# A change to a kernel

A Trainium2 kernel in raw Bass. Each change is traced through the code before it is run; then its result is given, and at the end why.

## The inputs

From the reference program:

~~~python
kernel_name = 'mk_conv_preact_d2_conv_nchw1024_r2_dc38d5'
_drawn_inputs = setup_inputs
def setup_inputs(seed: int=0):
    np.random.seed(seed)
    _w = jnp.asarray
    def _rec_inputs():
        import jax
        import jax.numpy as jnp
        _gk = jax.random.key(seed)
        x = -0.000125 + 0.9999 * jax.random.normal(jax.random.fold_in(_gk, 1), (8, 512, 32, 32), jnp.float32)
        return x
    x = _rec_inputs()
    def _L0_conv_setup():
        import jax, jax.numpy as jnp
        import numpy as np
        CS = 5
        PAD = CS // 2
        EPS = 1e-12
        key = jax.random.key(seed)
        k1, k2, k3 = jax.random.split(key, 3)
        B, C, H, W = (8, 512, 32, 32)
        OC, INC = (512, C + CS * CS)
        feature = jax.random.normal(k1, (B, C, H, W), dtype=jnp.float32)
        conv_w = jax.random.normal(k2, (OC, INC), dtype=jnp.float32) * 0.02
        conv_b = jax.random.normal(k3, (OC,), dtype=jnp.float32) * 0.02
        return {'feature': feature, 'conv_w': conv_w, 'conv_b': conv_b}
    _L0_conv_all = _L0_conv_setup()
    _L0_conv_in = {k: v for k, v in _L0_conv_all.items() if k in ('conv_w', 'conv_b')}
    del _L0_conv_all
    def _L1_conv_setup():
        import jax, jax.numpy as jnp
        import numpy as np
        K = 5
        PAD = K // 2
        EPS = 1e-12
        key = jax.random.key(seed)
        k1, k2, k3 = jax.random.split(key, 3)
        b, c, h, w = (8, 512, 32, 32)
        out_ch = 512
        feature = jax.random.normal(k1, (b, c, h, w), dtype=jnp.float32)
        conv_w = jax.random.normal(k2, (out_ch, c + K * K), dtype=jnp.float32) * 0.02
        conv_b = jax.random.normal(k3, (out_ch,), dtype=jnp.float32) * 0.02
        return {'feature': feature, 'conv_w': conv_w, 'conv_b': conv_b}
    _L1_conv_all = _L1_conv_setup()
    _L1_conv_in = {k: v for k, v in _L1_conv_all.items() if k in ('conv_w', 'conv_b')}
    del _L1_conv_all
    return {'x': x, 'L0_conv_conv_w': _L0_conv_in['conv_w'], 'L0_conv_conv_b': _L0_conv_in['conv_b'], 'L1_conv_conv_w': _L1_conv_in['conv_w'], 'L1_conv_conv_b': _L1_conv_in['conv_b']}
def setup_inputs(seed=0):
    import zlib
    import numpy as np
    out = dict(_drawn_inputs(seed))
    spreads = {}
    factors = {'L0_conv_conv_b': 4.569, 'L1_conv_conv_b': 4.788}
    for name, (base, spread) in spreads.items():
        noise = np.random.default_rng([zlib.crc32(name.encode()), seed]).standard_normal(out[name].shape)
        drawn = base * np.exp(spread * noise) if base else spread * noise
        out[name] = jnp.asarray(drawn.astype(out[name].dtype))
    for name, factor in factors.items():
        out[name] = (out[name] * factor).astype(out[name].dtype)
    return out
~~~

## The kernel

This version passes the check below. Parts that the changes do not touch are left out, as marked.

~~~python
from contextlib import ExitStack
import concourse.bass as bass
from concourse import mybir
ALU = mybir.AluOpType
ACT = mybir.ActivationFunctionType
AX = mybir.AxisListType
F32 = mybir.dt.float32
F16 = mybir.dt.float16
I32 = mybir.dt.int32
P = 128
HALF = 512
BATCHES, LAYERS = 8, 2
UNITS = BATCHES * LAYERS
LEAD = 2
RING = 4
V_SCALE = 256.0
W_SCALE = 1024.0
def unit_layer(u):
    if u <= LEAD:
        return 0
    return 1 if u % 2 or u > UNITS - LEAD - 2 else 0
def unit_batch(u):
    if u <= LEAD:
        return u
    if unit_layer(u) == 0:
        return (u + LEAD) // 2
    return (u - LEAD - 1) // 2 if u < UNITS - LEAD else u - BATCHES
ORDER = [(unit_layer(u), unit_batch(u)) for u in range(UNITS)]
assert sorted(ORDER) == [(l, b) for l in range(LAYERS) for b in range(BATCHES)]
def build(nc, x, w0, b0, w1, b1, out):
    B, C, HI, WI = x.shape
    PIX = HI * WI
    KT = C // P
    CI = w0.shape[1]
    S = 5
    R = S // 2
    NS = S * S
    GROUP = C // 32
    ROWS = P // WI
    BLOCKS = PIX // P
    BAND = (ROWS + 2 * R) * WI
    PAIRS = BLOCKS // 2
    REACH = 2 * R * WI + S
    CENTRE = R * WI + R
    SPAN = HALF // WI
    PW = WI + 2 * R
    PSZ = PW * (HI + 2 * R)
    BACK = 64
    NROWS = BACK + NS + 1
    MIR = (HI - 1) * PW + WI
    GPAD = 64
    GSZ = GPAD + BLOCKS * P * BAND + GPAD
    GROUPS = 2 * KT
    BN = 6
# ... lines 55 to 57 left out
    x_v = x.rearrange("b (t p) h w -> b p t (h w)", p=P)
    out_v = out.rearrange("b (t p) h w -> b p t (h w)", p=P)
    ctx = ExitStack()
    with ctx:
        def sb(name, shape, dt):
            return ctx.enter_context(nc.sbuf_tensor(name, shape, dt))
        def ps(name, shape, dt):
            return ctx.enter_context(nc.psum_tensor(name, shape, dt))
        def sem(name):
            return ctx.enter_context(nc.semaphore(name))
        band_dram = nc.dram_tensor("band_dram", (2, GSZ), F32)
        rows_dram = nc.dram_tensor("rows_dram", (2, (NS + 1) * PSZ), F32)
        xs = sb("xs", [P, RING, KT, PIX], F32)
        opnd = sb("opnd", [P, RING, 2, KT, PIX], F16)
        wh = sb("wh", [P, LAYERS, KT, C], F16)
        whh = sb("whh", [P, LAYERS, KT, C], F16)
        wl = sb("wl", [P, LAYERS, KT, C], F16)
        wvol = sb("wvol", [P, LAYERS, C], F16)
        vol = sb("vol", [P, PIX], F16)
        v2 = sb("v2", [P, 2, PIX], F32)
        band = sb("band", [P, PAIRS, HALF], F32)
        skew = sb("skew", [P, BLOCKS, REACH], F32)
        nbr = sb("nbr", [P, BLOCKS, NROWS], F32)
        rows = sb("rows", [NROWS, PSZ], F32)
        mirror = sb("mirror", [NS, HI * PW], F32)
        rn_far = sb("rn_far", [NS, HI * PW], F32)
        rn_own = sb("rn_own", [NS, HI * PW], F32)
        corr = sb("corr", [NS, PIX], F32)
        act_out = sb("act_out", [P, 2, HALF], F32)
        ident = sb("ident", [P, P], F32)
        avg = sb("avg", [P, P], F32)
# ... lines 89 to 103 left out
        wup = sb("wup", [P, LAYERS, KT], F32)
        wdown = sb("wdown", [P, LAYERS, KT], F32)
        bias = sb("bias", [P, LAYERS, KT], F32)
        w_raw = [opnd[:, RING - LAYERS + l, :, :, :].rearrange("p a t n -> p (a t n)").bitcast(F32)
                 [:, 0:KT * CI].rearrange("p (t n) -> p t n", t=KT) for l in range(LAYERS)]
        conv_ps = ps("conv_ps", [P, 4, HALF], F32)
        gram_ps = ps("gram_ps", [P, 2, HALF], F32)
        turn_ps = ps("turn_ps", [P, 2, HALF], F32)
        const_step = sem("const_step")
        pads_out = sem("pads_out")
        w_in = [sem(f"w_in{l}") for l in range(LAYERS)]
        x_in = [[sem(f"x_in{q}_{t}") for t in range(KT)] for q in range(2)]
        x_out = [sem(f"x_out{t}") for t in range(KT)]
        w_step = sem("w_step")
        w_scaled = sem("w_scaled")
        w_turned = sem("w_turned")
        w_high = sem("w_high")
        w_half = sem("w_half")
        w_low = sem("w_low")
# ... lines 123 to 129 left out
        gram = sem("gram")
        band_sb = sem("band_sb")
# ... lines 132 to 140 left out
        corr_step = sem("corr_step")
        vol_high = sem("vol_high")
        vol_low = sem("vol_low")
        conv = sem("conv")
        relu = sem("relu")
        x_sum = sem("x_sum")
        CONSTS = 11
        BN_STEPS = KT + KT + 2
        GN_STEPS = 11
        RN_STEPS = 8
        CORR_STEPS = 3
        W_STEPS = 5
        W_HIGHS = KT + 2
        W_LOWS = KT + 1
        def wait(eng, s, value):
            if not isinstance(value, int) or value > 0:
                eng.wait_ge(s, value)
        def ring_slot(b):
            return b % RING
        def slots(eng, step):
            for k in range(-1, UNITS + 1):
                step(k, k, 0)
        def valid(u):
            return 0 <= u < UNITS
        def w_turned_at(l, n):
            return conv_ps[:, n, :] if l == 0 and n < KT else gram_ps[:, n % 2, :]
        FIRST_AT = lambda k0: 0 if k0 == 1 else 2
        V2_ON_POOL = (0, 1)
        AFFINE_AT = lambda k0: 0 if k0 > 1 else FIRST_AT(k0)
        NORM_AT = lambda k0: {0: 4, 1: 1}.get(k0, 2)
        TURN_AT = lambda k0: 5 if k0 == 0 else 4
        HOLD = 1
        W_AT = 3
        block = ctx.enter_context(nc.Block())
        @block.sync
        def _(sp):
            def load(b, slot, q):
                for t in range(KT):
                    sp.dma_start(xs[:, slot, t, :], x_v[b, :, t, :]).then_inc(x_in[q][t], 16)
            def load_weights(l):
                sp.dma_start(w_raw[l], weights[l].rearrange("(t p) c -> p t c", p=P)).then_inc(w_in[l], 16)
                with nc.allow_non_contiguous_dma(reason="512 bias values, once"):
                    sp.dma_start(bias[:, l, :], biases[l].rearrange("(t p) -> p t", p=P)).then_inc(w_in[l], 16)
            load(0, 0, 0)
            load(1, 1, 1)
            for l in range(LAYERS):
                load_weights(l)
            sp.wait_ge(const_step, CONSTS)
            for q in range(2):
                sp.dma_start(band_dram[q:q + 1, 0:GPAD], rows[0:1, 0:GPAD]).then_inc(pads_out, 16)
                sp.dma_start(band_dram[q:q + 1, GSZ - GPAD:GSZ], rows[0:1, 0:GPAD]).then_inc(pads_out, 16)
            sp.wait_ge(pads_out, 64)
            sp.wait_ge(bn_step, BN_STEPS)
            load(2, 2, 0)
            def tile_out(k, k0, i, t):
                b = unit_batch(k0 - 1) + 2 * i
                sp.wait_ge(x_sum, GROUPS * (k - 1) + 2 * t + 2)
                sp.dma_start(out_v[b, :, t, :], xs[:, ring_slot(b), t, :]).then_inc(x_out[t], 16)
            def tile_in(k, k0, i, t):
                b_0 = unit_batch(k0 - 1)
                b = b_0 + 2 * i
                if b_0 + RING < BATCHES:
                    sp.wait_ge(x_out[t], 16 * (b + 1))
                    sp.dma_start(xs[:, ring_slot(b), t, :], x_v[b + RING, :, t, :]).then_inc(x_in[b_0 % 2][t], 16)
            def band_through_dram(k, q):
                for p in range(PAIRS):
                    sp.wait_ge(band_sb, PAIRS * k + p + 1)
                    dst = bass.AP(band_dram, q * GSZ + GPAD + 2 * p * P * BAND,
                                  [[BAND, P], [P * BAND, 2], [1, BAND]])
                    sp.dma_start(dst, band[:, p, :].rearrange("p (a n) -> p a n", a=2)).then_inc(band_out, 16)
                sp.wait_ge(band_out, 16 * PAIRS * (k + 1))
                src = bass.AP(band_dram, q * GSZ + GPAD - R, [[BAND + 1, P], [P * BAND, BLOCKS], [1, REACH]])
                sp.dma_start(skew[:, :, :], src).then_inc(skew_in, 16)
# ... lines 214 to 217 left out
                             rows[BACK:NROWS, :]).then_inc(rows_out, 16)
            def views_from_dram(k, q):
                sp.wait_ge(rows_out, 16 * (k + 1))
                base = q * (NS + 1) * PSZ
                sp.dma_start(mirror[:, 0:MIR],
                             bass.AP(rows_dram, base, [[S * PSZ + 1, S], [PSZ + PW, S], [1, MIR]])
                             ).then_inc(mirror_in, 16)
# ... lines 225 to 228 left out
                             bass.AP(rows_dram, base + NS * PSZ + R * PW + R, [[0, NS], [1, MIR]])
                             ).then_inc(mirror_in, 16)
            def step(k, k0, i):
                finished = valid(k0 - 1) and unit_layer(k0 - 1) == 1
                if valid(k0):
                    band_through_dram(k, k0 % 2)
                if k0 == 0:
                    sp.wait_ge(bn_step, 2 * BN_STEPS)
                    load(3, 3, 1)
                if finished:
                    tile_out(k, k0, i, 0)
                    tile_in(k, k0, i, 0)
                    tile_out(k, k0, i, 1)
                if valid(k0):
                    rows_to_dram(k, k0 % 2)
                if finished:
                    tile_in(k, k0, i, 1)
                if valid(k0):
                    views_from_dram(k, k0 % 2)
                if finished:
                    for t in range(2, KT):
                        tile_out(k, k0, i, t)
                    for t in range(2, KT):
                        tile_in(k, k0, i, t)
            slots(sp, step)
            for t in range(KT):
                sp.wait_ge(x_out[t], 16 * BATCHES)
        @block.gpsimd
        def _(pool):
# ... lines 258 to 270 left out
            pool.memset(rows[:, :], 0.0).then_inc(const_step, 1)
            pool.memset(band[:, 0, 0:R * WI], 0.0).then_inc(const_step, 1)
            pool.memset(band[:, PAIRS - 1, HALF - R * WI:HALF], 0.0).then_inc(const_step, 1)
            pool.memset(vol[:, :], 0.0).then_inc(const_step, 1)
            pool.memset(wvol[:, :, :], 0.0).then_inc(const_step, 1)
            pool.memset(nbr[:, :, NS:BACK], 0.0).then_inc(const_step, 1)
            def scaled_weights(l):
                pool.wait_ge(w_step, W_STEPS * (l + 1))
                for m in range(KT):
                    last = pool.tensor_scalar(w_raw[l][:, m, :], w_raw[l][:, m, :], wup[:, l, m:m + 1], W_SCALE,
                                              ALU.mult, ALU.mult)
                last.then_inc(w_scaled, 1)
            def half_weights(l):
                for t in range(KT):
                    pool.wait_ge(w_high, W_HIGHS * l + t + 1)
                    pool.tensor_scalar(whh[:, l, t, :], wh[:, l, t, :], 0.5, 1.0, ALU.mult, ALU.mult
                                       ).then_inc(w_half, 1)
            def correlation(k):
                own = rows[0:NS, :].rearrange("s (h w) -> s h w", w=PW)[:, R:R + HI, R:R + WI]
                mir, far, near = (a[:, :].rearrange("s (h w) -> s h w", w=PW)[:, :, 0:WI]
                                  for a in (mirror, rn_far, rn_own))
                dst = corr[:, :].rearrange("s (h w) -> s h w", w=WI)
                pool.wait_ge(mirror_in, 48 * (k + 1))
                pool.wait_ge(rows_v, k + 1)
                pool.wait_ge(rows_a, k + 1)
                pool.tensor_tensor(mir, mir, near, ALU.mult).then_inc(corr_step, 1)
                wait(pool, vol_low, k)
                wait(pool, vol_high, 2 * k)
                pool.tensor_tensor(dst, own, far, ALU.mult).then_inc(corr_step, 1)
                pool.wait_ge(corr_step, CORR_STEPS * k + 2)
                pool.tensor_tensor(dst, dst, mir, ALU.add).then_inc(corr_step, 1)
            def double_tiles(u):
                pool.wait_ge(gn_step, GN_STEPS * (u + 1))
                for t in range(KT):
                    wait(pool, low, KT * u + t - 1)
                    pool.tensor_scalar(v2[:, t % 2, :], xs[:, ring_slot(unit_batch(u)), t, :],
                                       affine[:, 1, 0, t:t + 1], affine[:, 1, 1, t:t + 1], ALU.mult, ALU.add
                                       ).then_inc(twice, 1)
            def step(k, k0, i):
                if k0 == 0:
                    scaled_weights(0)
                if k0 + 1 in V2_ON_POOL:
                    double_tiles(k0 + 1)
                if k0 == 0:
                    half_weights(0)
                if valid(k0):
                    correlation(k)
                if k0 == 0:
                    scaled_weights(1)
                    half_weights(1)
            slots(pool, step)
        @block.tensor
        def _(pe):
# ... lines 324 to 329 left out
            def turn_weights(l, n):
                pe.wait_ge(w_scaled, l + 1)
                bank = w_turned_at(l, n)
                if l == 0 and n == KT:
                    pe.wait_ge(band_sb, PAIRS * 2)
                if l == 1:
                    pe.wait_ge(w_low, W_LOWS + max(n - 1, 0))
                for m in range(KT):
                    cols = slice(n * P, (n + 1) * P) if n < KT else slice(C, CI)
                    last = pe.transpose(bank[0:cols.stop - cols.start, m * P:(m + 1) * P],
                                        w_raw[l][:, m, cols], ident[:, :])
                last.then_inc(w_turned, 1)
            def channels(u, slot, l, g):
                m, n = g // 2, g % 2
                wait(pe, relu, GROUPS * u + g - 3)
                for t in range(KT):
                    for w, part in ((wh, 0), (wl, 0), (whh, 1)):
                        pe.matmul(conv_ps[:, g % 4, :], w[:, l, t, m * P:(m + 1) * P],
                                  opnd[:, slot, part, t, n * HALF:(n + 1) * HALF],
                                  start=(t == 0 and w is wh), stop=False)
            def volume(l, g):
                m, n = g // 2, g % 2
                pe.matmul(conv_ps[:, g % 4, :], wvol[0:96, l, m * P:(m + 1) * P],
                          vol[0:96, n * HALF:(n + 1) * HALF], start=False, stop=True).then_inc(conv, 1)
            def step(k, k0, i):
                if valid(k0):
                    slot = k0 % RING
                    pe.wait_ge(high, KT * (k + 1))
                    pe.wait_ge(low, KT * (k + 1))
                    if k0 == 2:
                        pe.wait_ge(w_low, W_LOWS * LAYERS)
                    for p in range(PAIRS):
                        wait(pe, band_sb, PAIRS * k + p - 1)
                        for j in range(2 * p, 2 * p + 2):
# ... lines 364 to 371 left out
                                                     start=(t == 0 and part == 0),
                                                     stop=(t == KT - 1 and part == 1))
                        last.then_inc(gram, 1)
                u0 = k0 - 1
                if valid(u0):
                    u = k - 1
                    l = unit_layer(u0)
                    slot = u0 % RING
                for g in range(GROUPS):
                    if valid(k0 + 1) and g == (1 if k0 == 1 else 2):
                        average(k + 1)
                    if k0 == 0 and g == 3:
                        for n in range(KT):
                            turn_weights(0, n)
                    if k0 == 1 and g == 1:
                        turn_weights(0, KT)
                    if k0 == 1 and g >= W_AT:
                        turn_weights(1, g - W_AT)
                    if valid(k0) and g == TURN_AT(k0):
                        pe.wait_ge(rn_step, RN_STEPS * (k + 1))
# ... lines 392 to 394 left out
                            last = pe.transpose(turn_ps[0:NROWS, j * P // HALF, j * P % HALF:j * P % HALF + P],
                                                nbr[:, j, :], ident[:, :])
                        last.then_inc(turned, 1)
                    if not valid(u0):
                        continue
                    if u0 in (0, LEAD + 1) and g == 0:
                        pe.wait_ge(w_half, KT * (l + 1))
                        pe.wait_ge(w_low, W_LOWS * l + KT)
                    channels(u, slot, l, g)
                    hold = 3 if u0 == UNITS - 1 else HOLD
                    if u0 in (0, LEAD + 1) and g == hold:
                        pe.wait_ge(w_low, W_LOWS * (l + 1))
                    if g == hold:
                        pe.wait_ge(vol_high, 2 * (u + 1))
                        pe.wait_ge(vol_low, u + 1)
                        for h in range(hold):
                            volume(l, h)
                    if g >= hold:
                        volume(l, g)
            slots(pe, step)
        @block.scalar
        def _(act):
            act.wait_ge(const_step, CONSTS)
            act.activation(carrier[:, 8:9], ident[:, 0:1], ACT.Sqrt)
            def high_weights(l, n):
                act.wait_ge(w_turned, (KT + 1) * l + n + 1)
                if n < KT:
                    act.activation(wh[:, l, n, :], w_turned_at(l, n), ACT.Copy).then_inc(w_high, 1)
                    return
                for at in (0, 32):
                    act.activation(wvol[at:at + NS, l, :], w_turned_at(l, n)[0:NS, :], ACT.Copy
                                   ).then_inc(w_high, 1)
            def norm_tile(u, u0, i, t):
                xt = xs[:, ring_slot(unit_batch(u0) + 2 * i), t, :]
                act.activation(opnd[:, u0 % RING, 0, t, :], xt, ACT.Identity, bias=affine[:, 0, 1, t:t + 1],
                               scale=affine[:, 0, 0, t:t + 1]).then_inc(high, 1)
            def volume_high(u):
                act.wait_ge(corr_step, CORR_STEPS * (u + 1))
                wait(act, conv, GROUPS * u)
                for at in (0, 64):
                    act.activation(vol[at:at + NS, :], corr[:, :], ACT.Copy, scale=V_SCALE / 2
                                   ).then_inc(vol_high, 1)
            def step(k, k0, i):
                u0, u = k0 - 1, k - 1
                for p in range(PAIRS):
                    if valid(k0):
                        act.wait_ge(gram, PAIRS * k + p + 1)
                        if p == 0:
                            wait(act, band_out, 16 * PAIRS * k)
                        a = R * WI if p == 0 else 0
                        z = HALF - (R * WI if p == PAIRS - 1 else 0)
                        act.activation(band[:, p, a:z], gram_ps[:, p % 2, a:z], ACT.Copy).then_inc(band_sb, 1)
                if valid(u0):
                    volume_high(u)
                if k0 == 1:
                    high_weights(0, KT)
                for g in range(GROUPS):
                    if k0 == 1 and g >= W_AT:
                        high_weights(1, g - W_AT)
                    if g == FIRST_AT(k0) and valid(k0 + 1):
                        act.wait_ge(gn_step, GN_STEPS * (k + 1) + 4)
# ... lines 456 to 460 left out
                    if 0 <= t < KT and valid(k0 + 1):
                        if t == 0:
                            act.wait_ge(gn_step, GN_STEPS * (k + 2))
                        if k0 in (1, 2):
                            act.wait_ge(w_turned, (KT + 1) * k0)
                        norm_tile(k + 1, k0 + 1, i, t)
                    if k0 == 0 and g == 7:
                        for n in range(KT):
                            high_weights(0, n)
                    if g == TURN_AT(k0) and valid(k0):
                        act.wait_ge(turned, k + 1)
# ... lines 472 to 485 left out
        def _(dve):
            dve.wait_ge(const_step, CONSTS)
            def carry_dve(at):
                dve.memset(carrier[:, at:at + 1], 0.0)
            def unit_stats(k, k0, i):
                u, u0 = k + 1, k0 + 1
                b_0 = unit_batch(u0)
                slot = ring_slot(b_0 + 2 * i)
                base = BN_STEPS * u
                if unit_layer(u0) == 1:
                    wait(dve, x_sum, GROUPS * (u - 2))
                    if not isinstance(u, int):
                        carry_dve(KT)
                for t in range(KT):
                    if unit_layer(u0) == 0:
                        dve.wait_ge(x_in[b_0 % 2][t], 16 * (b_0 // 2 + 1 + i))
                        if not isinstance(u, int):
                            carry_dve(t)
                    for h in range(2):
                        last = dve.bn_stats(stats[:, t, h, :], xs[:, slot, t, h * HALF:(h + 1) * HALF])
                    last.then_inc(bn_step, 1)
                if k0 >= 0:
                    dve.wait_ge(group_avg, u)
                wait(dve, bn_step, base + KT)
                if not isinstance(u, int):
                    carry_dve(KT + 1)
                for t in range(KT):
                    dve.bn_aggr(mv[:, t, :], stats[:, t, :, :].rearrange("p h s -> p (h s)")).then_inc(bn_step, 1)
                dve.wait_ge(bn_step, base + 2 * KT)
                dve.tensor_tensor(gtmp[:, :], mv[:, :, 0], mv[:, :, 0], ALU.mult).then_inc(bn_step, 1)
                dve.wait_ge(bn_step, base + 2 * KT + 1)
                dve.tensor_tensor(mv[:, :, 1], mv[:, :, 1], gtmp[:, :], ALU.add).then_inc(bn_step, 1)
                if valid(k0 - 1):
                    volume_low(k)
            def unit_affine(k, k0):
                u = k + 1
                base = GN_STEPS * u
# ... lines 523 to 548 left out
            def low_tile(k, k0, i, t):
                u, slot = k + 1, (k0 + 1) % RING
                dve.wait_ge(gn_step, GN_STEPS * (k + 2))
                if k0 + 1 not in V2_ON_POOL:
                    wait(dve, low, KT * u + t - 1)
                    dve.tensor_scalar(v2[:, t % 2, :], xs[:, ring_slot(unit_batch(k0 + 1) + 2 * i), t, :],
                                      affine[:, 1, 0, t:t + 1], affine[:, 1, 1, t:t + 1], ALU.mult, ALU.add
                                      ).then_inc(twice, 1)
                dve.wait_ge(high, KT * u + t + 1)
                dve.wait_ge(twice, KT * u + t + 1)
                dve.scalar_tensor_tensor(out=opnd[:, slot, 1, t, :], in0=opnd[:, slot, 0, t, :], scalar=-2.0,
                                         in1=v2[:, t % 2, :], op0=ALU.mult, op1=ALU.add).then_inc(low, 1)
            def volume_low(k):
                u = k - 1
                dve.wait_ge(vol_high, 2 * u + 1)
                dve.scalar_tensor_tensor(out=vol[32:32 + NS, :], in0=corr[:, :], scalar=V_SCALE / 2,
                                         in1=vol[0:NS, :], op0=ALU.mult, op1=ALU.subtract).then_inc(vol_low, 1)
            def norms(k):
                base = RN_STEPS * k
                dve.wait_ge(skew_in, 16 * (k + 1))
# ... lines 569 to 614 left out
            def low_weights(l, n):
                if n < KT:
                    dve.wait_ge(w_high, W_HIGHS * l + n + 1)
                    dve.tensor_tensor(wl[:, l, n, :], w_turned_at(l, n), wh[:, l, n, :], ALU.subtract
                                      ).then_inc(w_low, 1)
                    return
                dve.wait_ge(w_high, W_HIGHS * (l + 1))
                dve.tensor_tensor(wvol[64:64 + NS, l, :], w_turned_at(l, n)[0:NS, :], wvol[0:NS, l, :],
                                  ALU.subtract).then_inc(w_low, 1)
            def step(k, k0, i):
                u0, u = k0 - 1, k - 1
                if valid(k0 + 1):
                    unit_stats(k, k0, i)
                elif valid(u0):
                    volume_low(k)
                if k0 == 0:
                    scale_weights(0)
                if k0 == 1:
                    low_weights(0, KT)
                for g in range(GROUPS):
                    if k0 == 1 and g >= W_AT:
                        low_weights(1, g - W_AT)
                    if g == AFFINE_AT(k0) and valid(k0 + 1):
                        unit_affine(k, k0)
# ... lines 639 to 644 left out
                    if 0 <= t < KT and valid(k0 + 1):
                        low_tile(k, k0, i, t)
                    if k0 == 0 and g == 7:
                        for n in range(KT):
                            low_weights(0, n)
                        scale_weights(1)
                    if k0 != 0 and g == TURN_AT(k0) and valid(k0):
                        first_rows(k)
                    if valid(u0):
                        m, n = g // 2, g % 2
                        xt = xs[:, ring_slot(unit_batch(u0) + 2 * i), m, n * HALF:(n + 1) * HALF]
                        dve.wait_ge(relu, GROUPS * u + g + 1)
                        dve.tensor_tensor(xt, xt, act_out[:, g % 2, :], ALU.add).then_inc(x_sum, 1)
            slots(dve, step)
_INS = ['x', 'L0_conv_conv_w', 'L0_conv_conv_b', 'L1_conv_conv_w', 'L1_conv_conv_b']
def kernel(**inputs):
    import numpy as _np
    import concourse.bacc as _bacc
    from concourse import mybir as _mybir
    from concourse.bass_utils import run_bass_kernel_spmd as _run
    nc = _bacc.Bacc("TRN2", target_bir_lowering=False, num_devices=1)
    arrays, args = {}, []
    for name in _INS:
        a = _np.ascontiguousarray(inputs[name])
        arrays[f"in_{name}_dram"] = a
        args.append(nc.dram_tensor(f"in_{name}_dram", a.shape, _mybir.dt.from_np(a.dtype), kind="ExternalInput").ap())
    x = arrays["in_x_dram"]
    out = nc.dram_tensor("out_0_dram", x.shape, _mybir.dt.from_np(x.dtype), kind="ExternalOutput").ap()
# ... lines 673 to 676 left out
~~~

## The check

Each version is built for the chip and then run in the instruction-level simulator with its race detector on. The run must end, and the outputs must be finite and agree with the reference within bounds. A version can fail by a data race, a semaphore race, a deadlock, NaN or inf, wrong values, a read of memory that it has not written, or a refusal by the build. The simulator fills memory that was never written with NaN and refuses most reads of bytes that still belong to an earlier tile.

## Change 1, to the kernel above

~~~diff
--- before.py
+++ after.py
@@ -11,20 +11,16 @@
 HALF = 512
 BATCHES, LAYERS = 8, 2
 UNITS = BATCHES * LAYERS
-LEAD = 2
+TEAM = 4
+LAG = 2
 RING = 4
+XRING = 5
 V_SCALE = 256.0
 W_SCALE = 1024.0
 def unit_layer(u):
-    if u <= LEAD:
-        return 0
-    return 1 if u % 2 or u > UNITS - LEAD - 2 else 0
+    return u // TEAM % LAYERS
 def unit_batch(u):
-    if u <= LEAD:
-        return u
-    if unit_layer(u) == 0:
-        return (u + LEAD) // 2
-    return (u - LEAD - 1) // 2 if u < UNITS - LEAD else u - BATCHES
+    return u // (LAYERS * TEAM) * TEAM + u % TEAM
 ORDER = [(unit_layer(u), unit_batch(u)) for u in range(UNITS)]
 assert sorted(ORDER) == [(l, b) for l in range(LAYERS) for b in range(BATCHES)]
 def build(nc, x, w0, b0, w1, b1, out):
@@ -45,7 +41,7 @@
     SPAN = HALF // WI
     PW = WI + 2 * R
     PSZ = PW * (HI + 2 * R)
-    BACK = 64
+    BACK = 32
     NROWS = BACK + NS + 1
     MIR = (HI - 1) * PW + WI
     GPAD = 64
@@ -67,13 +63,13 @@
             return ctx.enter_context(nc.semaphore(name))
         band_dram = nc.dram_tensor("band_dram", (2, GSZ), F32)
         rows_dram = nc.dram_tensor("rows_dram", (2, (NS + 1) * PSZ), F32)
-        xs = sb("xs", [P, RING, KT, PIX], F32)
+        xs = sb("xs", [P, XRING, KT, PIX], F32)
         opnd = sb("opnd", [P, RING, 2, KT, PIX], F16)
         wh = sb("wh", [P, LAYERS, KT, C], F16)
         whh = sb("whh", [P, LAYERS, KT, C], F16)
         wl = sb("wl", [P, LAYERS, KT, C], F16)
         wvol = sb("wvol", [P, LAYERS, C], F16)
-        vol = sb("vol", [P, PIX], F16)
+        vol = sb("vol", [P, 2, PIX], F16)
         v2 = sb("v2", [P, 2, PIX], F32)
         band = sb("band", [P, PAIRS, HALF], F32)
         skew = sb("skew", [P, BLOCKS, REACH], F32)
@@ -82,7 +78,6 @@
         mirror = sb("mirror", [NS, HI * PW], F32)
         rn_far = sb("rn_far", [NS, HI * PW], F32)
         rn_own = sb("rn_own", [NS, HI * PW], F32)
-        corr = sb("corr", [NS, PIX], F32)
         act_out = sb("act_out", [P, 2, HALF], F32)
         ident = sb("ident", [P, P], F32)
         avg = sb("avg", [P, P], F32)
@@ -104,15 +99,16 @@
         wup = sb("wup", [P, LAYERS, KT], F32)
         wdown = sb("wdown", [P, LAYERS, KT], F32)
         bias = sb("bias", [P, LAYERS, KT], F32)
-        w_raw = [opnd[:, RING - LAYERS + l, :, :, :].rearrange("p a t n -> p (a t n)").bitcast(F32)
-                 [:, 0:KT * CI].rearrange("p (t n) -> p t n", t=KT) for l in range(LAYERS)]
+        w_raw = [a[:, 0:KT * CI].rearrange("p (t n) -> p t n", t=KT) for a in (
+            opnd[:, RING - 1, :, :, :].rearrange("p a t n -> p (a t n)").bitcast(F32),
+            xs[:, XRING - 1, :, :].rearrange("p t n -> p (t n)"))]
         conv_ps = ps("conv_ps", [P, 4, HALF], F32)
         gram_ps = ps("gram_ps", [P, 2, HALF], F32)
         turn_ps = ps("turn_ps", [P, 2, HALF], F32)
         const_step = sem("const_step")
         pads_out = sem("pads_out")
         w_in = [sem(f"w_in{l}") for l in range(LAYERS)]
-        x_in = [[sem(f"x_in{q}_{t}") for t in range(KT)] for q in range(2)]
+        x_in = [[sem(f"x_in{q}_{t}") for t in range(KT)] for q in range(XRING)]
         x_out = [sem(f"x_out{t}") for t in range(KT)]
         w_step = sem("w_step")
         w_scaled = sem("w_scaled")
@@ -156,12 +152,16 @@
             if not isinstance(value, int) or value > 0:
                 eng.wait_ge(s, value)
         def ring_slot(b):
-            return b % RING
+            return b % XRING
         def slots(eng, step):
-            for k in range(-1, UNITS + 1):
+            for k in range(-1, UNITS + LAG):
                 step(k, k, 0)
         def valid(u):
             return 0 <= u < UNITS
+        def corr():
+            return rn_far[:, :].rearrange("s (h w) -> s h w", w=PW)[:, :, 0:WI]
+        def image(a):
+            return a.rearrange("p (h w) -> p h w", w=WI)
         def w_turned_at(l, n):
             return conv_ps[:, n, :] if l == 0 and n < KT else gram_ps[:, n % 2, :]
         FIRST_AT = lambda k0: 0 if k0 == 1 else 2
@@ -171,18 +171,19 @@
         TURN_AT = lambda k0: 5 if k0 == 0 else 4
         HOLD = 1
         W_AT = 3
+        W1_SLOT = 3
         block = ctx.enter_context(nc.Block())
         @block.sync
         def _(sp):
-            def load(b, slot, q):
+            def load(b):
                 for t in range(KT):
-                    sp.dma_start(xs[:, slot, t, :], x_v[b, :, t, :]).then_inc(x_in[q][t], 16)
+                    sp.dma_start(xs[:, ring_slot(b), t, :], x_v[b, :, t, :]).then_inc(x_in[ring_slot(b)][t], 16)
             def load_weights(l):
                 sp.dma_start(w_raw[l], weights[l].rearrange("(t p) c -> p t c", p=P)).then_inc(w_in[l], 16)
                 with nc.allow_non_contiguous_dma(reason="512 bias values, once"):
                     sp.dma_start(bias[:, l, :], biases[l].rearrange("(t p) -> p t", p=P)).then_inc(w_in[l], 16)
-            load(0, 0, 0)
-            load(1, 1, 1)
+            load(0)
+            load(1)
             for l in range(LAYERS):
                 load_weights(l)
             sp.wait_ge(const_step, CONSTS)
@@ -191,17 +192,16 @@
                 sp.dma_start(band_dram[q:q + 1, GSZ - GPAD:GSZ], rows[0:1, 0:GPAD]).then_inc(pads_out, 16)
             sp.wait_ge(pads_out, 64)
             sp.wait_ge(bn_step, BN_STEPS)
-            load(2, 2, 0)
-            def tile_out(k, k0, i, t):
-                b = unit_batch(k0 - 1) + 2 * i
-                sp.wait_ge(x_sum, GROUPS * (k - 1) + 2 * t + 2)
+            load(2)
+            def tile_out(u, t):
+                b = unit_batch(u)
+                sp.wait_ge(x_sum, GROUPS * u + 2 * t + 2)
                 sp.dma_start(out_v[b, :, t, :], xs[:, ring_slot(b), t, :]).then_inc(x_out[t], 16)
-            def tile_in(k, k0, i, t):
-                b_0 = unit_batch(k0 - 1)
-                b = b_0 + 2 * i
-                if b_0 + RING < BATCHES:
-                    sp.wait_ge(x_out[t], 16 * (b + 1))
-                    sp.dma_start(xs[:, ring_slot(b), t, :], x_v[b + RING, :, t, :]).then_inc(x_in[b_0 % 2][t], 16)
+            def tile_in(u, t):
+                b = unit_batch(u) + XRING
+                if b < BATCHES:
+                    sp.wait_ge(x_out[t], 16 * (b - XRING + 1))
+                    sp.dma_start(xs[:, ring_slot(b), t, :], x_v[b, :, t, :]).then_inc(x_in[ring_slot(b)][t], 16)
             def band_through_dram(k, q):
                 for p in range(PAIRS):
                     sp.wait_ge(band_sb, PAIRS * k + p + 1)
@@ -218,6 +218,8 @@
                              rows[BACK:NROWS, :]).then_inc(rows_out, 16)
             def views_from_dram(k, q):
                 sp.wait_ge(rows_out, 16 * (k + 1))
+                wait(sp, vol_high, 2 * k)
+                wait(sp, vol_low, k)
                 base = q * (NS + 1) * PSZ
                 sp.dma_start(mirror[:, 0:MIR],
                              bass.AP(rows_dram, base, [[S * PSZ + 1, S], [PSZ + PW, S], [1, MIR]])
@@ -229,27 +231,29 @@
                              bass.AP(rows_dram, base + NS * PSZ + R * PW + R, [[0, NS], [1, MIR]])
                              ).then_inc(mirror_in, 16)
             def step(k, k0, i):
-                finished = valid(k0 - 1) and unit_layer(k0 - 1) == 1
+                u = k0 - LAG
+                finished = valid(u) and unit_layer(u) == 1
+                left = valid(u - 1) and unit_layer(u - 1) == 1
                 if valid(k0):
                     band_through_dram(k, k0 % 2)
                 if k0 == 0:
                     sp.wait_ge(bn_step, 2 * BN_STEPS)
-                    load(3, 3, 1)
+                    load(3)
+                if k0 == TEAM:
+                    sp.wait_ge(w_turned, LAYERS * (KT + 1))
+                    load(4)
+                if left:
+                    for t in range(KT):
+                        tile_in(u - 1, t)
                 if finished:
-                    tile_out(k, k0, i, 0)
-                    tile_in(k, k0, i, 0)
-                    tile_out(k, k0, i, 1)
+                    tile_out(u, 0)
+                    tile_out(u, 1)
                 if valid(k0):
                     rows_to_dram(k, k0 % 2)
-                if finished:
-                    tile_in(k, k0, i, 1)
-                if valid(k0):
                     views_from_dram(k, k0 % 2)
                 if finished:
                     for t in range(2, KT):
-                        tile_out(k, k0, i, t)
-                    for t in range(2, KT):
-                        tile_in(k, k0, i, t)
+                        tile_out(u, t)
             slots(sp, step)
             for t in range(KT):
                 sp.wait_ge(x_out[t], 16 * BATCHES)
@@ -271,7 +275,7 @@
             pool.memset(rows[:, :], 0.0).then_inc(const_step, 1)
             pool.memset(band[:, 0, 0:R * WI], 0.0).then_inc(const_step, 1)
             pool.memset(band[:, PAIRS - 1, HALF - R * WI:HALF], 0.0).then_inc(const_step, 1)
-            pool.memset(vol[:, :], 0.0).then_inc(const_step, 1)
+            pool.memset(vol[:, :, :], 0.0).then_inc(const_step, 1)
             pool.memset(wvol[:, :, :], 0.0).then_inc(const_step, 1)
             pool.memset(nbr[:, :, NS:BACK], 0.0).then_inc(const_step, 1)
             def scaled_weights(l):
@@ -289,16 +293,13 @@
                 own = rows[0:NS, :].rearrange("s (h w) -> s h w", w=PW)[:, R:R + HI, R:R + WI]
                 mir, far, near = (a[:, :].rearrange("s (h w) -> s h w", w=PW)[:, :, 0:WI]
                                   for a in (mirror, rn_far, rn_own))
-                dst = corr[:, :].rearrange("s (h w) -> s h w", w=WI)
                 pool.wait_ge(mirror_in, 48 * (k + 1))
                 pool.wait_ge(rows_v, k + 1)
                 pool.wait_ge(rows_a, k + 1)
                 pool.tensor_tensor(mir, mir, near, ALU.mult).then_inc(corr_step, 1)
-                wait(pool, vol_low, k)
-                wait(pool, vol_high, 2 * k)
-                pool.tensor_tensor(dst, own, far, ALU.mult).then_inc(corr_step, 1)
+                pool.tensor_tensor(far, own, far, ALU.mult).then_inc(corr_step, 1)
                 pool.wait_ge(corr_step, CORR_STEPS * k + 2)
-                pool.tensor_tensor(dst, dst, mir, ALU.add).then_inc(corr_step, 1)
+                pool.tensor_tensor(far, far, mir, ALU.add).then_inc(corr_step, 1)
             def double_tiles(u):
                 pool.wait_ge(gn_step, GN_STEPS * (u + 1))
                 for t in range(KT):
@@ -313,11 +314,12 @@
                     double_tiles(k0 + 1)
                 if k0 == 0:
                     half_weights(0)
+                if k0 == W1_SLOT:
+                    half_weights(1)
                 if valid(k0):
                     correlation(k)
-                if k0 == 0:
+                if k0 == W1_SLOT - 1:
                     scaled_weights(1)
-                    half_weights(1)
             slots(pool, step)
         @block.tensor
         def _(pe):
@@ -331,7 +333,7 @@
                 pe.wait_ge(w_scaled, l + 1)
                 bank = w_turned_at(l, n)
                 if l == 0 and n == KT:
-                    pe.wait_ge(band_sb, PAIRS * 2)
+                    pe.wait_ge(band_sb, PAIRS)
                 if l == 1:
                     pe.wait_ge(w_low, W_LOWS + max(n - 1, 0))
                 for m in range(KT):
@@ -347,17 +349,17 @@
                         pe.matmul(conv_ps[:, g % 4, :], w[:, l, t, m * P:(m + 1) * P],
                                   opnd[:, slot, part, t, n * HALF:(n + 1) * HALF],
                                   start=(t == 0 and w is wh), stop=False)
-            def volume(l, g):
+            def volume(u, l, g):
                 m, n = g // 2, g % 2
                 pe.matmul(conv_ps[:, g % 4, :], wvol[0:96, l, m * P:(m + 1) * P],
-                          vol[0:96, n * HALF:(n + 1) * HALF], start=False, stop=True).then_inc(conv, 1)
+                          vol[0:96, u % 2, n * HALF:(n + 1) * HALF], start=False, stop=True).then_inc(conv, 1)
             def step(k, k0, i):
                 if valid(k0):
                     slot = k0 % RING
                     pe.wait_ge(high, KT * (k + 1))
                     pe.wait_ge(low, KT * (k + 1))
-                    if k0 == 2:
-                        pe.wait_ge(w_low, W_LOWS * LAYERS)
+                    if k0 in (1, W1_SLOT + 1):
+                        pe.wait_ge(w_low, W_LOWS * (1 if k0 == 1 else LAYERS))
                     for p in range(PAIRS):
                         wait(pe, band_sb, PAIRS * k + p - 1)
                         for j in range(2 * p, 2 * p + 2):
@@ -372,20 +374,22 @@
                                                      start=(t == 0 and part == 0),
                                                      stop=(t == KT - 1 and part == 1))
                         last.then_inc(gram, 1)
-                u0 = k0 - 1
-                if valid(u0):
-                    u = k - 1
-                    l = unit_layer(u0)
-                    slot = u0 % RING
+                u = k0 - LAG
+                if valid(u):
+                    l = unit_layer(u)
+                    slot = u % RING
                 for g in range(GROUPS):
-                    if valid(k0 + 1) and g == (1 if k0 == 1 else 2):
+                    if valid(k0 + 1) and g == 2:
                         average(k + 1)
                     if k0 == 0 and g == 3:
-                        for n in range(KT):
+                        for n in range(KT + 1):
                             turn_weights(0, n)
-                    if k0 == 1 and g == 1:
-                        turn_weights(0, KT)
-                    if k0 == 1 and g >= W_AT:
+                    if k0 == 0 and g == 7:
+                        pe.wait_ge(w_half, KT)
+                        pe.wait_ge(w_low, KT)
+                        for h in range(4):
+                            channels(0, 0, 0, h)
+                    if k0 == W1_SLOT and g >= W_AT:
                         turn_weights(1, g - W_AT)
                     if valid(k0) and g == TURN_AT(k0):
                         pe.wait_ge(rn_step, RN_STEPS * (k + 1))
@@ -395,22 +399,19 @@
                             last = pe.transpose(turn_ps[0:NROWS, j * P // HALF, j * P % HALF:j * P % HALF + P],
                                                 nbr[:, j, :], ident[:, :])
                         last.then_inc(turned, 1)
-                    if not valid(u0):
+                    if not valid(u):
                         continue
-                    if u0 in (0, LEAD + 1) and g == 0:
-                        pe.wait_ge(w_half, KT * (l + 1))
-                        pe.wait_ge(w_low, W_LOWS * l + KT)
-                    channels(u, slot, l, g)
-                    hold = 3 if u0 == UNITS - 1 else HOLD
-                    if u0 in (0, LEAD + 1) and g == hold:
-                        pe.wait_ge(w_low, W_LOWS * (l + 1))
-                    if g == hold:
+                    if u == TEAM and g == 0:
+                        pe.wait_ge(w_half, KT * LAYERS)
+                        pe.wait_ge(w_low, W_LOWS * LAYERS)
+                    if g == 0:
                         pe.wait_ge(vol_high, 2 * (u + 1))
                         pe.wait_ge(vol_low, u + 1)
-                        for h in range(hold):
-                            volume(l, h)
-                    if g >= hold:
-                        volume(l, g)
+                    if u == 0 and g == 0:
+                        pe.wait_ge(w_low, W_LOWS)
+                    if u > 0 or g >= 4:
+                        channels(u, slot, l, g)
+                    volume(u, l, g)
             slots(pe, step)
         @block.scalar
         def _(act):
@@ -425,17 +426,17 @@
                     act.activation(wvol[at:at + NS, l, :], w_turned_at(l, n)[0:NS, :], ACT.Copy
                                    ).then_inc(w_high, 1)
             def norm_tile(u, u0, i, t):
-                xt = xs[:, ring_slot(unit_batch(u0) + 2 * i), t, :]
+                xt = xs[:, ring_slot(unit_batch(u0)), t, :]
                 act.activation(opnd[:, u0 % RING, 0, t, :], xt, ACT.Identity, bias=affine[:, 0, 1, t:t + 1],
                                scale=affine[:, 0, 0, t:t + 1]).then_inc(high, 1)
             def volume_high(u):
                 act.wait_ge(corr_step, CORR_STEPS * (u + 1))
-                wait(act, conv, GROUPS * u)
+                wait(act, conv, GROUPS * (u - 1))
                 for at in (0, 64):
-                    act.activation(vol[at:at + NS, :], corr[:, :], ACT.Copy, scale=V_SCALE / 2
+                    act.activation(image(vol[at:at + NS, u % 2, :]), corr(), ACT.Copy, scale=V_SCALE / 2
                                    ).then_inc(vol_high, 1)
             def step(k, k0, i):
-                u0, u = k0 - 1, k - 1
+                u0 = u = k0 - LAG
                 for p in range(PAIRS):
                     if valid(k0):
                         act.wait_ge(gram, PAIRS * k + p + 1)
@@ -444,12 +445,10 @@
                         a = R * WI if p == 0 else 0
                         z = HALF - (R * WI if p == PAIRS - 1 else 0)
                         act.activation(band[:, p, a:z], gram_ps[:, p % 2, a:z], ACT.Copy).then_inc(band_sb, 1)
-                if valid(u0):
-                    volume_high(u)
-                if k0 == 1:
-                    high_weights(0, KT)
+                if valid(k0 - 1):
+                    volume_high(k0 - 1)
                 for g in range(GROUPS):
-                    if k0 == 1 and g >= W_AT:
+                    if k0 == W1_SLOT and g >= W_AT:
                         high_weights(1, g - W_AT)
                     if g == FIRST_AT(k0) and valid(k0 + 1):
                         act.wait_ge(gn_step, GN_STEPS * (k + 1) + 4)
@@ -461,11 +460,11 @@
                     if 0 <= t < KT and valid(k0 + 1):
                         if t == 0:
                             act.wait_ge(gn_step, GN_STEPS * (k + 2))
-                        if k0 in (1, 2):
-                            act.wait_ge(w_turned, (KT + 1) * k0)
+                        if k0 + 1 == RING - 1:
+                            act.wait_ge(w_turned, KT + 1)
                         norm_tile(k + 1, k0 + 1, i, t)
                     if k0 == 0 and g == 7:
-                        for n in range(KT):
+                        for n in range(KT + 1):
                             high_weights(0, n)
                     if g == TURN_AT(k0) and valid(k0):
                         act.wait_ge(turned, k + 1)
@@ -490,25 +489,19 @@
             def unit_stats(k, k0, i):
                 u, u0 = k + 1, k0 + 1
                 b_0 = unit_batch(u0)
-                slot = ring_slot(b_0 + 2 * i)
+                slot = ring_slot(b_0)
                 base = BN_STEPS * u
                 if unit_layer(u0) == 1:
-                    wait(dve, x_sum, GROUPS * (u - 2))
-                    if not isinstance(u, int):
-                        carry_dve(KT)
+                    wait(dve, x_sum, GROUPS * (u - TEAM + 1))
                 for t in range(KT):
                     if unit_layer(u0) == 0:
-                        dve.wait_ge(x_in[b_0 % 2][t], 16 * (b_0 // 2 + 1 + i))
-                        if not isinstance(u, int):
-                            carry_dve(t)
+                        dve.wait_ge(x_in[slot][t], 16 * (b_0 // XRING + 1))
                     for h in range(2):
                         last = dve.bn_stats(stats[:, t, h, :], xs[:, slot, t, h * HALF:(h + 1) * HALF])
                     last.then_inc(bn_step, 1)
                 if k0 >= 0:
                     dve.wait_ge(group_avg, u)
                 wait(dve, bn_step, base + KT)
-                if not isinstance(u, int):
-                    carry_dve(KT + 1)
                 for t in range(KT):
                     dve.bn_aggr(mv[:, t, :], stats[:, t, :, :].rearrange("p h s -> p (h s)")).then_inc(bn_step, 1)
                 dve.wait_ge(bn_step, base + 2 * KT)
@@ -516,7 +509,7 @@
                 dve.wait_ge(bn_step, base + 2 * KT + 1)
                 dve.tensor_tensor(mv[:, :, 1], mv[:, :, 1], gtmp[:, :], ALU.add).then_inc(bn_step, 1)
                 if valid(k0 - 1):
-                    volume_low(k)
+                    volume_low(k0 - 1)
             def unit_affine(k, k0):
                 u = k + 1
                 base = GN_STEPS * u
@@ -551,18 +544,17 @@
                 dve.wait_ge(gn_step, GN_STEPS * (k + 2))
                 if k0 + 1 not in V2_ON_POOL:
                     wait(dve, low, KT * u + t - 1)
-                    dve.tensor_scalar(v2[:, t % 2, :], xs[:, ring_slot(unit_batch(k0 + 1) + 2 * i), t, :],
+                    dve.tensor_scalar(v2[:, t % 2, :], xs[:, ring_slot(unit_batch(k0 + 1)), t, :],
                                       affine[:, 1, 0, t:t + 1], affine[:, 1, 1, t:t + 1], ALU.mult, ALU.add
                                       ).then_inc(twice, 1)
                 dve.wait_ge(high, KT * u + t + 1)
                 dve.wait_ge(twice, KT * u + t + 1)
                 dve.scalar_tensor_tensor(out=opnd[:, slot, 1, t, :], in0=opnd[:, slot, 0, t, :], scalar=-2.0,
                                          in1=v2[:, t % 2, :], op0=ALU.mult, op1=ALU.add).then_inc(low, 1)
-            def volume_low(k):
-                u = k - 1
+            def volume_low(u):
                 dve.wait_ge(vol_high, 2 * u + 1)
-                dve.scalar_tensor_tensor(out=vol[32:32 + NS, :], in0=corr[:, :], scalar=V_SCALE / 2,
-                                         in1=vol[0:NS, :], op0=ALU.mult, op1=ALU.subtract).then_inc(vol_low, 1)
+                dve.scalar_tensor_tensor(out=image(vol[32:32 + NS, u % 2, :]), in0=corr(), scalar=V_SCALE / 2,
+                                         in1=image(vol[0:NS, u % 2, :]), op0=ALU.mult, op1=ALU.subtract).then_inc(vol_low, 1)
             def norms(k):
                 base = RN_STEPS * k
                 dve.wait_ge(skew_in, 16 * (k + 1))
@@ -622,17 +614,17 @@
                 dve.tensor_tensor(wvol[64:64 + NS, l, :], w_turned_at(l, n)[0:NS, :], wvol[0:NS, l, :],
                                   ALU.subtract).then_inc(w_low, 1)
             def step(k, k0, i):
-                u0, u = k0 - 1, k - 1
+                u0 = u = k0 - LAG
                 if valid(k0 + 1):
                     unit_stats(k, k0, i)
-                elif valid(u0):
-                    volume_low(k)
+                elif valid(k0 - 1):
+                    volume_low(k0 - 1)
                 if k0 == 0:
                     scale_weights(0)
-                if k0 == 1:
-                    low_weights(0, KT)
+                if k0 == W1_SLOT - 1:
+                    scale_weights(1)
                 for g in range(GROUPS):
-                    if k0 == 1 and g >= W_AT:
+                    if k0 == W1_SLOT and g >= W_AT:
                         low_weights(1, g - W_AT)
                     if g == AFFINE_AT(k0) and valid(k0 + 1):
                         unit_affine(k, k0)
@@ -645,14 +637,13 @@
                     if 0 <= t < KT and valid(k0 + 1):
                         low_tile(k, k0, i, t)
                     if k0 == 0 and g == 7:
-                        for n in range(KT):
+                        for n in range(KT + 1):
                             low_weights(0, n)
-                        scale_weights(1)
                     if k0 != 0 and g == TURN_AT(k0) and valid(k0):
                         first_rows(k)
                     if valid(u0):
                         m, n = g // 2, g % 2
-                        xt = xs[:, ring_slot(unit_batch(u0) + 2 * i), m, n * HALF:(n + 1) * HALF]
+                        xt = xs[:, ring_slot(unit_batch(u0)), m, n * HALF:(n + 1) * HALF]
                         dve.wait_ge(relu, GROUPS * u + g + 1)
                         dve.tensor_tensor(xt, xt, act_out[:, g % 2, :], ALU.add).then_inc(x_sum, 1)
             slots(dve, step)
@@ -662,7 +653,7 @@
     import concourse.bacc as _bacc
     from concourse import mybir as _mybir
     from concourse.bass_utils import run_bass_kernel_spmd as _run
-    nc = _bacc.Bacc("TRN2", target_bir_lowering=False, num_devices=1)
+    nc = _bacc.Bacc("TRN2", target_bir_lowering=False, num_devices=1, dynamic_dma_scratch_size=1024)
     arrays, args = {}, []
     for name in _INS:
         a = _np.ascontiguousarray(inputs[name])
~~~

### Trace

1. The hunks in order.
- `unit_layer`/`unit_batch`: units 0-3 are layer 0 of batches 0-3, 4-7 are layer 1, 8-11 and 12-15 the same for batches 4-7.
- `BACK` 64 to 32: `nbr`, `rows`, `turn_ps[0:NROWS]`.
- `xs` gets 5 slots, `vol` two halves, `corr` moves into `rn_far`.
- `w_raw[0]` lies in `opnd` slot 3, `w_raw[1]` in `xs` slot 4. `x_in` is per slot.
- `LAG = 2`: the convolution of unit u runs in slot u+2.
- sync: loads, `tile_out`, `tile_in`, two new waits before the views.
- gpsimd: `far` written in place; layer-1 weights in slots 2 and 3.
- tensor: `turn_weights(0, KT)` and four early `channels` in slot 0, `turn_weights(1, ...)` in slot 3; the `band_sb` wait is halved.
- scalar and vector: shifted units, `image`/`corr()` views, weight work moved.
- `dynamic_dma_scratch_size=1024`.

2. Does SBUF fit? The larger printed tiles, bytes per partition: xs 81920, opnd 65536, wh/whh/wl 24576, wvol 2048, vol 4096, v2 8192, band 8192, skew 4256, nbr 1856, rows 5184, three view tiles 13824, act_out 4096, ident and avg 1024: 224800. The lines left out are small tiles. Growth is 16384 + 2048 - 4096 - 1024 = 13312. The Trainium skill gives 224 KiB active less a 16 KiB descriptor scratch. If the new argument is that scratch in bytes, 15360 come back, more than the growth. All printed DMAs come from sync, so the software rings carry nothing here.

3. Does the batch ring hold? Layer-1 unit 4 (batch 0) takes statistics in slot 3 with `x_sum` at 8*(4-4+1)=8, so unit 0's additions of slot 2 are in. `tile_out(4)` issues in slot 6; `tile_in(4)` in slot 7 waits `x_out[t]` for 16 and stands before `tile_out(5)`, so only one transfer counts on that semaphore then. Batch 5 goes to slot 0, and unit 9 waits `x_in[0][t]` for 16*(5//5+1)=32. The last, batch 7, loads in slot 9 for unit 11, read in slot 10. Batch 4's load in slot 4 waits `w_turned` for 10, after every read of `w_raw[1]`. This ring is ordered.

4. Does `opnd` wrap safely? Slot k writes unit k+1 into (k+1)%4, last read by the convolution of unit k-3 in slot k-1. The relu lines are left out. For `w_raw[0]`, unit 3 has `if k0 + 1 == RING - 1: act.wait_ge(w_turned, KT + 1)`, that is 5, and `low_tile` follows through `high`. The raw weights are closed by that line.

5. Can the views overwrite `rn_far` early? For unit k, sync waits `vol_high` 2k and `vol_low` k, which cover both readers of unit k-1. `far` spans 31*36+32 = 1148 = `MIR` elements, all loaded. The third correlation step waits for `corr_step` 3k+2, covering both products. The reads have initialised bytes.

6. Is `vol` double-buffered right? `volume_high(u)` waits `conv` 8(u-1), the end of unit u-2, which used the same half. `volume_low` starts both SBUF inputs at partition 0 and writes at 32. In slot 16, `volume_high(15)` and the `elif valid(k0 - 1)` branch run; PE uses unit 15 in slot 17. All units are covered. The new start `BACK = 32` with 26 rows stays in one quadrant.

7. Slot 0 on PE: `turn_weights(0, 4)` writes `gram_ps` bank 0 after `band_sb` 4, unit 0's four copies. The early channels wait `w_half` 4 and `w_low` 4, so the four `conv_ps` banks have been read. In slot 1, `pe.wait_ge(w_low, 5)` holds unit 1's gram until bank 0's weights are evacuated. In slot 2 the volumes of groups 0-3 add to groups begun in slot 0, each in its own bank. No cycle appears: slot 1 has no convolution, so `average(2)` at g=2 is reached freely although ACT and DVE need it at their g=0.

8. Slot 3 on PE: `turn_weights(1, n)` at g = 3..7 writes `gram_ps[:, n % 2, :]`. Is unit 3's gram out of those banks? Its waits are `pe.wait_ge(w_scaled, 2)` and `pe.wait_ge(w_low, W_LOWS + max(n - 1, 0))`, so 5 for n=0 and n=1. In the old code, layer 1 turned in slot 1 behind `pe.wait_ge(band_sb, PAIRS * 2)`, which covered units 0 and 1. That wait is now `PAIRS`, met in slot 0, and no `band_sb` wait comes with the move.

9. What does PE know of ACT's copies in slot 3? The gram loop waits `PAIRS * k + p - 1`: 11, 12, 13, 14 for p = 0..3. Values 15 and 16 belong to `act.activation(band[:, p, a:z], gram_ps[:, p % 2, a:z], ...)` for p=2 (bank 0) and p=3 (bank 1). Neither is waited for.

10. Could another chain order them?
- Channels g=0..2 with u=1 wait `relu` 8+g-3, at most 7: ACT's slot 2. Group 3 waits 8, also slot 2; only group 4 waits 9, and it follows `turn_weights(1, 1)`.
- `vol_high` 4 and `vol_low` 2 concern units 0 and 1, done by slot 2.
- `w_scaled` 2 comes from gpsimd in slot 2 after `correlation(2)`, and `w_low` 5 from slot 0.
- `high` and `low` at 16 come from slot 2.
- `rn_step` for unit 3 does depend on all four band copies through `skew_in`, but it stands after `turn_weights(1, 1)` within g=4.

11. `average(4)` at g=2 is left out. On the printed side, unit 4's `bn_step` increments precede `volume_low(2)`, so they depend on no ACT work of slot 3. Its result could hardly sit in the gram banks: the old slot 1 issued `turn_weights(0, KT)` straight after it with no wait for a reader of it. Nothing printed makes `average` a wait for these copies.

12. So the transposes for n=0 and n=1 write banks 0 and 1 while ACT's reads of the same banks for pairs 2 and 3 of unit 3 are unordered with them. Three convolution groups make the overlap unlikely in time, yet issue order on PE says nothing of ACT's completion. The Trainium skill's PSUM page requires any two engines on one bank and quadrant to be guarded by a semaphore.

13. Weighing: rings, volumes, `rn_far` and weights close by their waits. The unguarded reuse of `gram_ps` in slot 3 is missing from the program on every schedule, and is the fault expected first, as a data race in PSUM. The remaining doubt is an unseen wait in `average`.

Verdict before the run: it fails with a data race (chance of passing: 19 in 100).

### Result

The version failed with a data race.

~~~text
PsumBankConflict: PSUM bank conflict (core 0): PE WRITE(gram_ps) and the earlier Activation READ(gram_ps) both use PSUM bank 4, partitions 0-31, and nothing orders them: the earlier instruction is Activation instruction #60 and engine PE is only synchronized with Activation instructions through #59.
Prior Instruction I-3982 : ACT Activation wait:S[gram]>=15 out=[dt.float32@band_set+1024:[[2048, 128], [1, 512]]] in=[dt.float32@gram_ps_set:[[1024, 128], [1, 512]], 0, 1, 0] func=ActivationFunctionType.Copy  update:S[band_sb]++1
Current Instruction I-1160 :  PE Matmult wait:S[w_low]>=5 out=[dt.float32@gram_ps_set:[[1024, 128], [1, 128]]] in=[dt.float32@ident_set:[[128, 128], [1, 128]], dt.float32@xs_set+16384:[[20480, 128], [1, 128]]] start_tensor_calc=True stop_tensor_calc=True is_transpose=True tile_size=(128, 128) tile_position=(0, 0) 
~~~

## Trying a fix

Steps 8 to 12 found this fault. In the message, Activation's `gram` 15 is 4*3+2+1, unit 3's pair 2 in bank 0; PE's `w_low` 5 and source offset 16384 mark `turn_weights(1, 0)` in slot 3. Pair 3 and bank 1 have the same gap; `band_sb` 16 covers both.

~~~diff
--- before.py
+++ after.py
@@ -336,4 +336,5 @@
                     pe.wait_ge(band_sb, PAIRS)
                 if l == 1:
+                    pe.wait_ge(band_sb, PAIRS * (W1_SLOT + 1))
                     pe.wait_ge(w_low, W_LOWS + max(n - 1, 0))
                 for m in range(KT):
~~~

`band_sb` reaches 16 only when ACT has copied all four pairs of unit 3, so both gram banks are free before either transpose. ACT makes those copies at the head of slot 3, before any `w_turned` wait for layer 1, and their gram products are already issued on PE, so no cycle appears. No space is added. The rings and volume halves recount cleanly; the remaining doubt is a later fault in slots the first run may not have reached, or in lines left out. Chance of passing: 84 in 100.

The patched version passed the check.

The run confirms that the wait removes the reported race and that no deadlock or other fault follows within the check; the patched version was not run on a chip. The patch cures the fault. For `turn_weights(1, 0)` a count of 15 would free bank 0, so 16 gives up a possible overlap of that turn with pair 3's copy. One wait in `step`, before the first layer-1 turn, would serve as well.

## Why change 1 failed

The rule comes from the Trainium skill's PSUM page: two engines on one bank and quadrant need a semaphore between them, and the hardware does not arbitrate. Before the change, the wait in `turn_weights(0, KT)` stood ahead of the layer-1 turns in slot 1 and covered every unit copied by then. The hazard is real on a chip, but convolution groups 0 to 2 issued in between make an overlap there unlikely; not run.

The trace in hindsight. The forecast was right. Step 9 decided it, with step 10, and both hold: no wait before `turn_weights(1, 0)` reaches the copies of pairs 2 and 3. The result settles the doubt of step 11 for the reported copy: the left-out `average` brings no wait for it. The n=1 turn on the next bank follows from the code and was not reported. Step 2 guessed the meaning of `dynamic_dma_scratch_size`; the patched version was built and passed. Step 4 leaned on left-out relu lines, and the timing remark of step 12 was an estimate.

To carry over. When work that borrows a PSUM bank moves to a later slot, recount what orders it behind the bank's earlier users: a wait, direct or through a chain of other waits, must cover the last access by another engine before the new place, not before the old one.
